# A change to a kernel

A Trainium2 kernel in raw Bass. Each change is traced through the code before it is run; then its result is given, and at the end why.

## The inputs

The reference program's inputs, by name, type and shape:

~~~text
x: float32 [8, 128, 128]
cond_512: float32 [8, 64]
L0_cond_W_dec: float32 [64, 3870]
L0_cond_b_dec: float32 [3870]
L0_cond_V: float32 [30, 128]
L0_ffn_q_w: float32 [128, 128]
L0_ffn_q_b: float32 [128]
L0_ffn_k_w: float32 [128, 64]
L0_ffn_k_b: float32 [64]
L0_ffn_v_w: float32 [128, 64]
L0_ffn_v_b: float32 [64]
L0_ffn_o_w: float32 [128, 128]
L0_ffn_o_b: float32 [128]
L0_ffn_router_w: float32 [128, 8]
L0_ffn_router_b: float32 [8]
L0_ffn_w1: float32 [8, 128, 256]
L0_ffn_b1: float32 [8, 256]
L0_ffn_w2: float32 [8, 256, 128]
L0_ffn_b2: float32 [8, 128]
L1_cond_k_aff_w: float32 [128, 64]
L1_cond_k_aff_b: float32 [128]
L1_cond_k_w: float32 [128, 128]
L1_cond_k_b: float32 [128]
L1_cond_o_aff_w: float32 [128, 64]
L1_cond_o_aff_b: float32 [128]
L1_cond_o_w: float32 [128, 128]
L1_cond_o_b: float32 [128]
L1_ffn_router_w: float32 [8, 128]
L1_ffn_w1: float32 [8, 128, 512]
L1_ffn_w2: float32 [8, 512, 128]
~~~

## The kernel

This version passes the check below. Parts that the changes do not touch are left out, as marked.

~~~python
from contextlib import ExitStack
import concourse.bass as bass
from concourse import mybir
BATCH, SEQ, D = 8, 128, 128
TOK = BATCH * SEQ
HALF = 512
HALVES = TOK // HALF
PER_HALF = HALF // SEQ
COND = 64
RANK = 30
HEADS, KPH = 16, 4
GROUPS = HEADS // 4
E = 8
CHUNKS = (256 // 128, 512 // 128)
H1, D1 = 16, D // 16
NEAR = H1 // 2 + 1
MOE_SCALE = 0.3
DEMOD_EPS = 1e-8
TOP_EPS = 1e-8
F32 = mybir.dt.float32
FR = mybir.dt.float32r
F16 = mybir.dt.float16
ALU = mybir.AluOpType
ACT = mybir.ActivationFunctionType
AX = mybir.AxisListType
def columns(*fields):
    at, found = 0, {}
    for name, width in fields:
        found[name] = (at, at + width)
        at += width
    return found, at
ROWS = 32
COND_AT, COND_W = columns(("cond", ROWS), ("ubias", 128), ("kaff", D), ("oaff", D), ("wdec", ROWS * D))
QKV = 3 * HEADS * KPH
PROJ_AT, PROJ_W = columns(("vt", 128), ("w", QKV), ("bias", QKV), ("one", 1), ("mq", 1), ("mk", 1), ("vrep", 128), ("ident", 128))
CONST_AT, CONST_W = columns(
    ("ident", 128), ("wk", D), ("wk_t", D), ("wo_t", D), ("kb", D), ("ow", GROUPS * D), ("rw0", E), ("rw1", E),
    ("rb", BATCH * E), ("rank", BATCH * E), ("b1", E * CHUNKS[0]), ("ob0", 1), ("ob1", 1))
JOBS = [(layer, e, half) for layer in range(2) for e in range(E) for half in range(HALVES)]
CHUNK_LIST = [(j, fc) for j, (layer, _, _) in enumerate(JOBS) for fc in range(CHUNKS[layer])]
FIRST_CHUNK = {j: c for c, (j, fc) in enumerate(CHUNK_LIST) if fc == 0}
END_CHUNK = {j: c + 1 for c, (j, fc) in enumerate(CHUNK_LIST)}
JOBS_PER_LAYER = E * HALVES
WARM_UP = 14
LAG = 2
def program(nc, cond_pack, proj_pack, x_t, const_pack, sel_pack, w_layer0, w_layer1, out):
    with ExitStack() as ctx:
        def sb(name, shape, dt=F32):
            return ctx.enter_context(nc.sbuf_tensor(name, shape, dt))
        def sem(name):
            return ctx.enter_context(nc.semaphore(name))
        bank = [ctx.enter_context(nc.psum_tensor(f"bank{i}", [128, 512], F32)) for i in range(8)]
        early = sb("early", [128, COND_W])
        condp = early[0:COND + 1, :]
        ao = early[:, 0:GROUPS * TOK].rearrange("p (g n) -> p g n", g=GROUPS)
        projp = sb("projp", [128, PROJ_W])
# ... lines 57 to 59 left out
        const = sb("const", [128, CONST_W])
        selp = sb("selp", [16, E * 128 + 128])
        raw = sb("raw", [128, 2, 1024])
        def C(name):
            a, b = CONST_AT[name]
            return const[:, a:b]
        def PP(name):
            a, b = PROJ_AT[name]
            return projp[:, a:b]
        def CP(name):
            a, b = COND_AT[name]
            return condp[:, a:b]
        ones32 = sb("ones32", [128, 32])
        eps = sb("eps", [128, 1])
        ident16 = sb("ident16", [128, 128], F16)
        sel = sb("sel", [16, E * 128], FR)
        probs = sb("probs", [128, 2, 4, 512])
        urows = probs[:, 0, 0:2, :].rearrange("p a b -> p (a b)")
        urep = sb("urep", [128, BATCH, 4, ROWS])
        ubias = sb("ubias", [128, 8])
        wfull = sb("wfull", [128, QKV])
        wc = sb("wc", [128, QKV], FR)
        wst = sb("wst", [128, 2, 512], FR)
        vst = sb("vst", [128, 128], FR)
        ts = sb("ts", [128, TOK], FR)
        hi16 = sb("hi16", [128, 2, 512], F16)
        kop = sb("kop", [128, GROUPS, TOK], F16)
        val = sb("val", [128, BATCH, 512])
        qop = sb("qop", [128, 2, 512], F16)
        negm = sb("negm", [128, 2, GROUPS, 128], F16)
        rz = sb("rz", [128, 512])
        newton = sb("newton", [128, 512])
# ... lines 92 to 110 left out
        wmod = sb("wmod", [128, BATCH, D])
        kx2 = val[:, 0:4, :].rearrange("p a b -> p (a b)").rearrange("p (b c) -> p b c", b=BATCH)
        gram = val[:, 4:6, :].rearrange("p t (s h) -> p t s h", s=H1)
        amat = val[:, 6:8, :].rearrange("p i (t s h) -> p i t s h", t=2, s=H1)
        dots = early[:, 0:2 * NEAR * D]
        att_t = early[:, 2 * NEAR * D:2 * NEAR * D + 2 * SEQ].rearrange("p (i c) -> p i c", i=2)
        diag = probs[:, 0, 0:2, :].rearrange("p a b -> p (a b)").rearrange("p (b c) -> p b c", b=BATCH)
        prod = probs[:, :, :, :].rearrange("p i a b -> p i (a b)")
        small = sb("small", [128, 2, 2, 2, H1])
        def view(t, first, dims):
            a = t[:, ...] if not isinstance(t, bass.AP) else t
            return bass.AP(tensor=a.tensor, offset=a.offset + first, ap=[list(a.ap[0]), *[list(x) for x in dims]])
        ld_proj, ld_cond, ld_x, ld_const = sem("ld_proj"), sem("ld_cond"), sem("ld_x"), sem("ld_const")
        ld_w = [sem("ld_w_even"), sem("ld_w_odd")]
        stored = sem("stored")
        zeros_made, consts_made = sem("zeros_made"), sem("consts_made")
        wstack_mm, wstack_done = sem("wstack_mm"), sem("wstack_done")
        u_mm, u_rows, u_tr, u_done = sem("u_mm"), sem("u_rows"), sem("u_tr"), sem("u_done")
        style_mm, ubias_done, style_done = sem("style_mm"), sem("ubias_done"), sem("style_done")
        demod_mm, demod_read, diag_done = sem("demod_mm"), sem("demod_read"), sem("diag_done")
        wmod_mm, wmod_done, wsq_done, val_clear = sem("wmod_mm"), sem("wmod_done"), sem("wsq_done"), sem("val_clear")
        t_mm, t_hi, t_done = sem("t_mm"), sem("t_hi"), sem("t_done")
        proj_mm, k_hi, k_done, v_done, hs_done = sem("proj_mm"), sem("k_hi"), sem("k_done"), sem("v_done"), sem("hs_done")
        q_mm, q_hi, s1_mm, mx_done = sem("q_mm"), sem("q_hi"), sem("s1_mm"), sem("mx_done")
        negm_mm, q_done, s2_mm, exp_done = sem("negm_mm"), sem("q_done"), sem("s2_mm"), sem("exp_done")
        av_mm, log_done, inv_done, ao_done = sem("av_mm"), sem("log_done"), sem("inv_done"), sem("ao_done")
        mo_mm, mo_done, mo_split = sem("mo_mm"), sem("mo_done"), sem("mo_split")
        rt_mm, rt_sub, rt_exp, parts_done = sem("rt_mm"), sem("rt_sub"), sem("rt_exp"), sem("parts_done")
        parts_tr, comb_done, b2_mm, acc_init = sem("parts_tr"), sem("comb_done"), sem("b2_mm"), sem("acc_init")
        w_done, h_mm, gelu_done, hi_done, lo_done, y_mm = (
            sem("w_done"), sem("h_mm"), sem("gelu_done"), sem("hi_done"), sem("lo_done"), sem("y_mm"))
        cb_mm, cb_read, weighted_done, acc_done, x1_done = (
            sem("cb_mm"), sem("cb_read"), sem("weighted_done"), sem("acc_done"), sem("x1_done"))
        kx_dup = sem("kx_dup")
        kx_mm, kx_done, sub_done, soft_exp, a_done, prod_near, prod_far = (
            sem("kx_mm"), sem("kx_done"), sem("sub_done"), sem("soft_exp"), sem("a_done"), sem("prod_near"), sem("prod_far"))
        att_mm, att_read = sem("att_mm"), sem("att_read")
        out_done, mo_tile, mo_tile_read, acc_zero = sem("out_done"), sem("mo_tile"), sem("mo_tile_read"), sem("acc_zero")
        dve_chain, pool_chain = sem("dve_chain"), sem("pool_chain")
        block = ctx.enter_context(nc.Block())
        def weight_slot(k):
            return 512 * (k % 6) if k < E else 1024 * ((k - E + 1) % 3)
        def slot_free(k):
            if k < E:
                return k - 6 if k >= 6 else None
            return {0: 3, 1: 5, 2: 7}.get(k - E, k - 3)
        UNITS = [(kind, half, i) for half in range(HALVES)
                 for kind, n in (("k", GROUPS), ("v", half), ("hs", 1)) for i in range(n)]
        PROJ_BANKS = [3, 4, 5, 6, 7]
        def unit_free(u):
            kind = UNITS[u][0]
            n = sum(1 for x in UNITS[:u + 1] if x[0] == kind)
            return {"k": k_done, "v": v_done, "hs": hs_done}[kind], n
        @block.sync
        def _(sp):
            sp.dma_start(condp, cond_pack[:]).then_inc(ld_cond, 16)
            sp.dma_start(projp[:], proj_pack[:]).then_inc(ld_proj, 16)
            sp.dma_start(xT[:], x_t[:]).then_inc(ld_x, 16)
            sp.dma_start(const[:], const_pack[:]).then_inc(ld_const, 16)
            sp.dma_start(selp[:], sel_pack[:]).then_inc(ld_const, 16)
            for k in range(2 * E):
                if k >= 2:
                    sp.wait_ge(w_done, k - 1)
                layer, e = divmod(k, E)
                w = (w_layer0, w_layer1)[layer]
                width = 2 * CHUNKS[layer] * 128
                sp.dma_start(raw[:, k % 2, 0:width], w[:, e, :]).then_inc(ld_w[k % 2], 16)
            for half in range(HALVES):
                sp.wait_ge(out_done, half + 1)
                sp.dma_start(out[:, half * HALF:(half + 1) * HALF],
                             xhs[:, half * HALF:(half + 1) * HALF]).then_inc(stored, 16)
            sp.wait_ge(stored, 16 * HALVES)
        @block.tensor
        def _(pe):
            def mm(dst, lhs, rhs, start=True, stop=True, **kw):
                return nc.tensor.matmul(dst, lhs, rhs, start=start, stop=stop, **kw)
            pe.wait_ge(zeros_made, 1)
            for _ in range(WARM_UP):
                mm(bank[7][:], negm[:, 0, 0, :], negm[:, 0, :, :].rearrange("p g t -> p (g t)"))
            pe.wait_ge(ld_cond, 16)
            a = COND_AT["wdec"][0]
            for n in range(2):
                for c in range(4):
                    m = mm(bank[1 + n][32 * c:32 * c + 32, :], CP("cond"),
                           condp[:, a + D * (8 * c + 4 * n):a + D * (8 * c + 4 * n + 4)], tile_position=(0, 32 * c))
                m.then_inc(u_mm, 1)
            cond = CP("cond")[:, 0:BATCH]
            mm(bank[0][:, 0:8], CP("ubias"), cond)
            mm(bank[0][:, 8:16], CP("kaff"), cond)
            mm(bank[0][:, 16:24], CP("oaff"), cond).then_inc(style_mm, 1)
            pe.wait_ge(ld_proj, 16)
            mm(bank[3][:, 0:QKV], PP("vt"), PP("w")).then_inc(wstack_mm, 1)
            pe.wait_ge(u_rows, 2)
            for k in range(8):
                nc.tensor.transpose(bank[4 + k // 4][:, 128 * (k % 4):128 * (k % 4 + 1)],
                                    urows[:, 128 * k:128 * (k + 1)], PP("ident")).then_inc(u_tr, 1)
            pe.wait_ge(u_done, 1)
            pe.wait_ge(ld_x, 16)
            for b in range(BATCH):
                m = mm(bank[1 + b // PER_HALF][:, SEQ * (b % PER_HALF):SEQ * (b % PER_HALF + 1)],
                       urep[:, b, :, :].rearrange("p a b -> p (a b)"), xT[:, SEQ * b:SEQ * (b + 1)])
                if b % PER_HALF == PER_HALF - 1:
                    m.then_inc(t_mm, 1)
            pe.wait_ge(wstack_done, 1)
            for u, (kind, half, i) in enumerate(UNITS):
                if u == 0 or UNITS[u - 1][1] != half:
                    pe.wait_ge(t_done, half + 1)
                if u >= len(PROJ_BANKS):
                    pe.wait_ge(*unit_free(u - len(PROJ_BANKS)))
                dst = bank[PROJ_BANKS[u % len(PROJ_BANKS)]]
# ... lines 221 to 229 left out
            def queries(b):
                if b >= 2:
                    pe.wait_ge(q_done, b - 1)
                for G in range(GROUPS):
                    m = mm(bank[1 + b % 2][:, 128 * G:128 * (G + 1)], wst[:, 0, 128 * G:128 * (G + 1)],
                           ts[:, SEQ * b:SEQ * (b + 1)], start=G == 0, stop=False, skip_group_check=True)
                m.then_inc(q_mm, 1)
            def first_scores(b, r):
                if b >= 1:
                    pe.wait_ge(exp_done, 4 * (b - 1) + r + 1)
                rows = slice(32 * r, 32 * r + 8)
                for G in range(GROUPS):
                    m = mm(bank[3 + r][:, 128 * G:128 * (G + 1)], hi16[rows, b % 2, 128 * G:128 * (G + 1)],
                           kop[rows, G, SEQ * b:SEQ * (b + 1)], tile_position=(32 * r, 0))
                m.then_inc(s1_mm, 1)
# ... lines 245 to 250 left out
            def minus_max(b):
                pe.wait_ge(mx_done, 4 * (b + 1))
                for G in range(GROUPS):
                    m = mm(bank[1 + b % 2][:, 128 * G:128 * (G + 1)], negm[:, b % 2, G, :], ident16[:],
                           start=False, stop=G == GROUPS - 1, skip_group_check=True)
                m.then_inc(negm_mm, 1)
            def sums(b, G):
                cols = slice(128 * G, 128 * (G + 1))
                for r in range(4):
                    h = 4 * G + r
                    mm(bank[7][32 * r:32 * r + 32, cols], val[:, b, 32 * h:32 * h + 32],
                       probs[:, b % 2, r, cols], tile_position=(0, 32 * r))
                for r in range(4):
                    m = mm(bank[0][32 * r:32 * r + 32, cols], ones32[:],
                           probs[:, b % 2, r, cols], tile_position=(0, 32 * r))
                if G == GROUPS - 1:
                    m.then_inc(av_mm, 1)
            def output_projection(half):
                pe.wait_ge(ao_done, PER_HALF * (half + 1))
                for G in range(GROUPS):
                    a = CONST_AT["ow"][0] + D * G
                    m = mm(bank[1 + half][:], const[:, a:a + D], ao[:, G, half * HALF:(half + 1) * HALF],
                           start=G == 0, stop=G == GROUPS - 1)
                m.then_inc(mo_mm, 1)
            minus_max(0)
            for b in range(BATCH):
                if b + 1 < BATCH:
                    queries(b + 1)
                pe.wait_ge(q_done, b + 1)
                for r in range(4):
                    rows = slice(32 * r, 32 * r + 32)
                    for G in range(GROUPS):
                        m = mm(bank[3 + r][:, 128 * G:128 * (G + 1)], kop[rows, G, SEQ * b:SEQ * (b + 1)],
                               qop[rows, b % 2, 128 * G:128 * (G + 1)], tile_position=(32 * r, 0))
                    m.then_inc(s2_mm, 1)
                if b + 1 < BATCH:
                    pe.wait_ge(q_hi, b + 2)
                if b + 1 < BATCH:
                    for r in range(4):
                        first_scores(b + 1, r)
                if b >= 1:
                    pe.wait_ge(ao_done, b)
                else:
                    pe.wait_ge(v_done, 1)
                pe.wait_ge(exp_done, 4 * (b + 1))
                sums(b, 0)
                sums(b, 1)
                sums(b, 2)
# ... lines 299 to 309 left out
            def route(layer):
# ... lines 311 to 327 left out
                for half in range(HALVES):
                    for t in range(PER_HALF):
                        m = nc.tensor.transpose(bank[(0, 7)[half]][0:16, 128 * t:128 * (t + 1)],
                                                parts[:, half * PER_HALF + t, :].bitcast(F32), C("ident"))
                    m.then_inc(parts_tr, 1)
                if layer == 0:
                    for half in range(HALVES):
                        pe.wait_ge(comb_done, half + 1)
                        mm(bank[(0, 7)[half]][:], selp[:, E * 128:], comb_t[:, half, :].bitcast(F32)).then_inc(b2_mm, 1)
            def slots(k, first, count):
                base = weight_slot(k) + 128 * first
                return slice(base, base + 128 * count)
            def first_product(c):
                j, fc = CHUNK_LIST[c]
                layer, e, half = JOBS[j]
                k = layer * E + e
                if fc == 0:
                    if j >= 2:
                        pe.wait_ge(cb_read, j - 1)
                    mm(bank[5 + j % 2][:], sel[:, 128 * e:128 * (e + 1)], comb_t[:, half, :]).then_inc(cb_mm, 1)
                    pe.wait_ge(w_done, k + 1)
                if c >= 3:
                    pe.wait_ge(gelu_done, c - 2)
                tokens = slice(half * HALF, (half + 1) * HALF)
                at = slots(k, fc, 1)
                dst = bank[1 + c % 3][:]
                if layer == 0 and c < 2:
                    pe.wait_ge(mo_done, HALVES)
                mm(dst, w_hi[:, at], mo_hi[:, tokens], stop=False)
                mm(dst, w_hi[:, at], mo_lo[:, tokens], start=False, stop=False)
                mm(dst, w_lo[:, at], mo_hi[:, tokens], start=False).then_inc(h_mm, 1)
# ... lines 359 to 364 left out
                    pe.wait_ge(weighted_done, j - 1)
                pe.wait_ge(lo_done, c + 1)
                at = slots(k, n + fc, 1)
                dst = bank[(4, 7)[j % 2]][:]
                mm(dst, w_hi[:, at], g_hi[:, c % 3, :], start=fc == 0, stop=False)
                mm(dst, w_hi[:, at], g_lo[:, c % 3, :], start=False, stop=False)
                mm(dst, w_lo[:, at], g_hi[:, c % 3, :], start=False, stop=fc == n - 1).then_inc(y_mm, 1)
            def experts(layer):
                first, end = FIRST_CHUNK[layer * JOBS_PER_LAYER], END_CHUNK[(layer + 1) * JOBS_PER_LAYER - 1]
                pe.wait_ge(mo_split, HALVES * (layer + 1))
                pe.wait_ge(comb_done, HALVES * (layer + 1))
                pe.wait_ge(wmod_done, 1)
                for c in range(first, end + LAG):
                    if c < end:
                        first_product(c)
                    if c - LAG >= first:
                        second_product(c - LAG)
            route(0)
            experts(0)
            for half in range(HALVES):
                pe.wait_ge(x1_done, half + 1)
                if half == 0:
                    pe.wait_ge(wmod_done, 1)
                for b in range(half * PER_HALF, (half + 1) * PER_HALF):
                    m = mm(bank[1 + half][:, SEQ * (b % PER_HALF):SEQ * (b % PER_HALF + 1)],
                           x1[:, SEQ * b:SEQ * (b + 1)], wmod[:, b, :])
                m.then_inc(kx_mm, 1)
            def output(b):
                pe.wait_ge(att_read, b + 1)
                if b >= 2:
                    pe.wait_ge(mo_tile_read, b - 1)
                mm(bank[5 + b % 2][:, 0:SEQ], C("wo_t"), att_t[:, b % 2, :]).then_inc(mo_tile, 1)
            for b in range(BATCH):
# ... lines 398 to 400 left out
                for s in range(H1):
                    if s == NEAR:
                        pe.wait_ge(prod_far, b + 1)
                    m = mm(bank[3 + b % 2][:, 0:128], prod[:, b % 2, 128 * s:128 * (s + 1)], C("ident"),
                           start=s == 0, stop=s == H1 - 1)
                m.then_inc(att_mm, 1)
                if b >= 1:
                    output(b - 1)
            output(BATCH - 1)
            route(1)
            experts(1)
        @block.scalar
        def _(act):
            def activate(dst, src, func, **kw):
                return nc.scalar.activation(dst, src, func, **kw)
            act.wait_ge(u_mm, 2)
            activate(urows[:, 512:1024], bank[2][:], ACT.Copy).then_inc(u_rows, 1)
            act.wait_ge(ubias_done, 1)
            for b in range(BATCH):
                if b % PER_HALF == 0:
                    act.wait_ge(t_mm, b // PER_HALF + 1)
                activate(ts[:, SEQ * b:SEQ * (b + 1)],
                         bank[1 + b // PER_HALF][:, SEQ * (b % PER_HALF):SEQ * (b % PER_HALF + 1)],
                         ACT.Identity, bias=ubias[:, b:b + 1]).then_inc(t_hi, 1)
            nk = 0
            for u, (kind, half, i) in enumerate(UNITS):
                src = bank[PROJ_BANKS[u % len(PROJ_BANKS)]][:]
                if kind == "hs":
                    continue
                act.wait_ge(proj_mm, u + 1)
                if kind == "k":
                    if nk >= 2:
                        act.wait_ge(k_done, nk - 1)
                    activate(hi16[:, nk % 2, :], src, ACT.Copy).then_inc(k_hi, 1)
                    nk += 1
                else:
                    act.wait_ge(val_clear, 1)
                    activate(val[:].rearrange("p b (h c) -> p (b h) c", h=HEADS)[:, :, 0:KPH],
                             src.rearrange("p (n c) -> p n c", c=KPH), ACT.Copy).then_inc(v_done, 1)
            def query_parts(b):
                act.wait_ge(q_mm, b + 1)
                if b < 2:
                    act.wait_ge(k_done, GROUPS * HALVES)
                else:
                    act.wait_ge(q_done, b - 1)
                activate(hi16[:, b % 2, :], bank[1 + b % 2][:], ACT.Copy).then_inc(q_hi, 1)
            def inverse_sums(b):
                act.wait_ge(av_mm, b + 1)
                if b >= 1:
                    act.wait_ge(ao_done, b)
                activate(rz[:], bank[0][:], ACT.Ln).then_inc(log_done, 1)
                act.wait_ge(log_done, b + 1)
                activate(rz[:], rz[:], ACT.Exp, scale=-1.0).then_inc(inv_done, 1)
            nc.scalar.preload_act_table_set("natural_log_exp_and_others")
            query_parts(0)
            for b in range(BATCH):
                if b + 1 < BATCH:
                    query_parts(b + 1)
                if b >= 1:
                    inverse_sums(b - 1)
                for r in range(4):
                    act.wait_ge(s2_mm, 4 * b + r + 1)
                    if b >= 2 and r == 0:
                        act.wait_ge(av_mm, b - 1)
                    activate(probs[:, b % 2, r, :], bank[3 + r][:], ACT.Exp,
                             scale=float(KPH) ** -0.5).then_inc(exp_done, 1)
            inverse_sums(BATCH - 1)
            def soft(q):
                act.wait_ge(sub_done, q + 1)
                pair = amat[:, q % 2, :, :, :].rearrange("p t s h -> p (t s h)")
                activate(pair, pair, ACT.Exp, scale=float(D1) ** -0.5).then_inc(soft_exp, 1)
            def block_output(b):
                act.wait_ge(mo_tile, b + 1)
                activate(mo[:, SEQ * b:SEQ * (b + 1)], bank[5 + b % 2][:, 0:SEQ],
                         ACT.Identity, scale=demod[:, 1, b:b + 1], bias=C("ob1")).then_inc(mo_tile_read, 1)
            def routing(layer):
                act.wait_ge(rt_sub, layer + 1)
                activate(rt[:, 1, :, :], rt[:, 0, :, :], ACT.Exp).then_inc(rt_exp, 1)
            def experts(layer):
                for c in range(FIRST_CHUNK[layer * JOBS_PER_LAYER], END_CHUNK[(layer + 1) * JOBS_PER_LAYER - 1]):
                    j, fc = CHUNK_LIST[c]
                    _, e, half = JOBS[j]
                    act.wait_ge(h_mm, c + 1)
                    if c >= 3:
                        act.wait_ge(lo_done, c - 2)
                    if layer == 0:
                        a = CONST_AT["b1"][0] + CHUNKS[0] * e + fc
                        activate(g[:, c % 3, :], bank[1 + c % 3][:], ACT.Gelu, bias=const[:, a:a + 1]).then_inc(gelu_done, 1)
                    else:
                        activate(g[:, c % 3, :], bank[1 + c % 3][:], ACT.Gelu).then_inc(gelu_done, 1)
                    act.wait_ge(gelu_done, c + 1)
                    if c >= 3:
                        act.wait_ge(y_mm, c - 2)
                    activate(g_hi[:, c % 3, :], g[:, c % 3, :], ACT.Copy).then_inc(hi_done, 1)
                    if fc == 0:
                        act.wait_ge(cb_mm, j + 1)
                        if j >= 2:
                            act.wait_ge(weighted_done, j - 1)
                        activate(cbs[:, j % 2, :], bank[5 + j % 2][:], ACT.Copy).then_inc(cb_read, 1)
            for half in range(HALVES):
                act.wait_ge(mo_mm, half + 1)
                activate(mo[:, half * HALF:(half + 1) * HALF], bank[1 + half][:], ACT.Identity,
                         bias=C("ob0")).then_inc(mo_done, 1)
            act.wait_ge(demod_mm, 1)
            activate(demod[:].rearrange("p w b -> p (w b)"), bank[3][:, 0:2 * BATCH], ACT.Sqrt, bias=eps[:]).then_inc(demod_read, 1)
            routing(0)
            act.wait_ge(wmod_mm, 1)
            for b in range(BATCH):
                ins = activate(wmod[:, b, :], bank[5 + b // PER_HALF][:, SEQ * (b % PER_HALF):SEQ * (b % PER_HALF + 1)],
                               ACT.Copy, scale=style[:, 0, b:b + 1])
            ins.then_inc(wmod_done, 1)
            experts(0)
            for half in range(HALVES):
                act.wait_ge(kx_done, half + 1)
                rows = kx2[:, half * PER_HALF:(half + 1) * PER_HALF, :]
                activate(rows[:, :, 128:256], rows[:, :, 0:128], ACT.Copy).then_inc(kx_dup, 1)
                if half == 0:
                    soft(0)
            for b in range(BATCH):
                if b % 2 == 0 and b + 2 < BATCH:
                    soft(b // 2 + 1)
                act.wait_ge(att_mm, b + 1)
                if b >= 2:
                    act.wait_ge(mo_tile, b - 1)
                activate(att_t[:, b % 2, :], bank[3 + b % 2][:, 0:128], ACT.Copy,
                         scale=style[:, 1, b:b + 1]).then_inc(att_read, 1)
                if b >= 1:
                    block_output(b - 1)
            block_output(BATCH - 1)
            routing(1)
            experts(1)
        @block.vector
        def _(dve):
            v = nc.vector
            linked = [0]
            def link(ins):
                ins.then_inc(dve_chain, 1)
                linked[0] += 1
                dve.wait_ge(dve_chain, linked[0])
            v.memset(negm[:], 0.0).then_inc(zeros_made, 1)
            v.memset(ones32[:], 1.0)
            link(v.memset(wst[:].bitcast(F32), 0.0))
            dve.wait_ge(u_mm, 1)
            v.tensor_copy(urows[:, 0:512], bank[1][:]).then_inc(u_rows, 1)
            dve.wait_ge(ld_proj, 16)
            dve.wait_ge(wstack_mm, 1)
            link(v.tensor_tensor(wfull[:], bank[3][:, 0:QKV], PP("bias"), ALU.add))
            dve.wait_ge(u_tr, 8)
            for blk in range(4):
                for n in range(2):
                    ins = v.tensor_copy(urep[:, :, blk, :].rearrange("p b (c k) -> p b c k", c=4)[:, :, :, 4 * n:4 * n + 4],
                                        view(bank[4 + n], 0, [[1, BATCH], [32, 4], [128, 4]]))
            ins.then_inc(u_done, 1)
            v.tensor_copy(ubias[:], bank[0][:, 0:8]).then_inc(ubias_done, 1)
            link(v.tensor_copy(style[:].rearrange("p w b -> p (w b)"), bank[0][:, 8:24]))
            v.tensor_tensor(style2[:], style[:], style[:], ALU.mult).then_inc(style_done, 1)
            v.tensor_copy(wc[:], wfull[:])
            link(v.tensor_copy(vst[:], PP("vrep")))
            for rows in (slice(32, 64), slice(96, 128)):
                v.tensor_tensor(vst[rows, :], PP("vrep")[rows, :], vst[rows, :].bitcast(F32), ALU.subtract)
                ins = v.tensor_tensor(wc[rows, :], wfull[rows, :], wc[rows, :].bitcast(F32), ALU.subtract)
            link(ins)
            for w in range(2):
                v.tensor_copy(view(wst[:, w, :], 0, [[32, HEADS], [4, 4], [1, KPH]]),
                              view(wc[:], 64 * w, [[KPH, HEADS], [0, 4], [1, KPH]]).bitcast(F32))
            v.tensor_copy(view(wst[:, 1, :], 16, [[32, HEADS]]), PP("one").to_broadcast([128, HEADS])).then_inc(wstack_done, 1)
            for b in range(BATCH):
                dve.wait_ge(t_hi, PER_HALF * (b // PER_HALF + 1))
                cols = slice(SEQ * b, SEQ * (b + 1))
                ins = v.scalar_tensor_tensor(
                    ts[64:128, cols], bank[1 + b // PER_HALF][64:128, SEQ * (b % PER_HALF):SEQ * (b % PER_HALF + 1)],
                    ubias[64:128, b:b + 1], ts[64:128, cols].bitcast(F32), ALU.add, ALU.subtract)
                if b % PER_HALF == PER_HALF - 1:
                    ins.then_inc(t_done, 1)
            nk = 0
            for u, (kind, half, i) in enumerate(UNITS):
                src = bank[PROJ_BANKS[u % len(PROJ_BANKS)]][:]
                tokens = slice(half * HALF, (half + 1) * HALF)
                if kind == "k":
                    nk += 1
                    dve.wait_ge(k_hi, nk)
                    v.scalar_tensor_tensor(kop[:, i, tokens], hi16[:, (nk - 1) % 2, :], PP("mk"), src,
                                           ALU.mult, ALU.add).then_inc(k_done, 1)
                elif kind == "hs":
                    dve.wait_ge(proj_mm, u + 1)
                    v.tensor_tensor(xhs[:, tokens], src, xT[:, tokens], ALU.add).then_inc(hs_done, 1)
            dve.wait_ge(ld_const, 32)
            v.memset(eps[:], DEMOD_EPS)
            v.tensor_copy(sel[:], selp[:, 0:E * 128])
            v.tensor_copy(ident16[:], C("ident")).then_inc(consts_made, 1)
            def normalise(b):
                dve.wait_ge(inv_done, b + 1)
                link(v.tensor_tensor(newton[:], bank[0][:], rz[:], ALU.mult))
                link(v.scalar_tensor_tensor(newton[:], newton[:], 2.0, rz[:], ALU.subtract, ALU.mult))
                v.scalar_tensor_tensor(ao[:, :, SEQ * b:SEQ * (b + 1)], bank[7][:].rearrange("p (g s) -> p g s", g=GROUPS),
                                       -1.0, newton[:].rearrange("p (g s) -> p g s", g=GROUPS),
                                       ALU.mult, ALU.mult).then_inc(ao_done, 1)
            for b in range(BATCH):
                for r in range(4):
                    dve.wait_ge(s1_mm, 4 * b + r + 1)
                    if b >= 2 and r == 0:
                        dve.wait_ge(negm_mm, b - 1)
                    v.tensor_reduce(negm[:, b % 2, :, 32 * r + 16:32 * r + 17],
                                    bank[3 + r][:].rearrange("p (g t) -> p g t", g=GROUPS),
                                    AX.X, ALU.max, negate=True).then_inc(mx_done, 1)
                dve.wait_ge(negm_mm, b + 1)
                dve.wait_ge(q_hi, b + 1)
                v.scalar_tensor_tensor(qop[:, b % 2, :], hi16[:, b % 2, :], PP("mq"), bank[1 + b % 2][:],
                                       ALU.mult, ALU.add).then_inc(q_done, 1)
                if b >= 1:
                    normalise(b - 1)
            normalise(BATCH - 1)
            dve.wait_ge(demod_read, 1)
            link(v.reciprocal(demod[:], demod[:]))
            for b in range(BATCH):
                ins = v.tensor_scalar(diag[:, b, :], C("ident"), demod[:, 0, b:b + 1], None, ALU.mult)
            ins.then_inc(diag_done, 1)
            def split_output(layer):
                for half in range(HALVES):
                    tokens = slice(half * HALF, (half + 1) * HALF)
                    if layer == 0:
                        dve.wait_ge(mo_done, half + 1)
                    else:
                        dve.wait_ge(mo_tile_read, PER_HALF * (half + 1))
                    link(v.tensor_copy(mo_hi[:, tokens], mo[:, tokens]))
                    v.tensor_tensor(mo_lo[:, tokens], mo[:, tokens], mo_hi[:, tokens].bitcast(F32),
                                    ALU.subtract).then_inc(mo_split, 1)
# ... lines 628 to 633 left out
                def pick(dst, values, largest):
                    link(v.tensor_tensor(key, values, largest.to_broadcast(wide), ALU.is_equal))
                    link(v.tensor_tensor(key, key, rank, ALU.mult))
                    link(v.tensor_reduce(most, key, AX.X, ALU.max))
                    link(v.tensor_tensor(dst, key, most.to_broadcast(wide), ALU.is_equal))
# ... lines 639 to 669 left out
            def weigh(j):
                dve.wait_ge(y_mm, END_CHUNK[j])
                dve.wait_ge(cb_read, j + 1)
                if j >= 2:
                    dve.wait_ge(acc_done, j - 1)
                v.tensor_tensor(weighted[:, j % 2, :], bank[(4, 7)[j % 2]][:], cbs[:, j % 2, :],
                                ALU.mult).then_inc(weighted_done, 1)
            def experts(layer):
                first, end = FIRST_CHUNK[layer * JOBS_PER_LAYER], END_CHUNK[(layer + 1) * JOBS_PER_LAYER - 1]
                for c in range(first, end + LAG):
                    if c < end:
                        dve.wait_ge(hi_done, c + 1)
                        if c >= 3:
                            dve.wait_ge(y_mm, c - 2)
                        v.tensor_tensor(g_lo[:, c % 3, :], g[:, c % 3, :], g_hi[:, c % 3, :].bitcast(F32),
                                        ALU.subtract).then_inc(lo_done, 1)
                    d = c - LAG
                    if first <= d and END_CHUNK[CHUNK_LIST[d][0]] == d + 1:
                        weigh(CHUNK_LIST[d][0])
# ... lines 689 to 696 left out
            def keys(half):
                dve.wait_ge(kx_mm, half + 1)
                v.tensor_tensor(kx2[:, half * PER_HALF:(half + 1) * PER_HALF, 0:128],
                                bank[1 + half][:].rearrange("p (t c) -> p t c", t=PER_HALF),
                                view(C("kb"), 0, [[0, PER_HALF], [1, 128]]), ALU.add).then_inc(kx_done, 1)
            def scores(q):
                i = q % 2
                pair = kx2[:, 2 * q:2 * q + 2, :]
                dve.wait_ge(kx_dup, q // 2 + 1)
                link(v.tensor_tensor(dots.rearrange("p (t s c) -> p t s c", t=2, s=NEAR),
                                     view(pair, 0, [[256, 2], [0, NEAR], [1, 128]]),
                                     view(pair, 0, [[256, 2], [D1, NEAR], [1, 128]]), ALU.mult))
                link(v.tensor_reduce(gram[:, :, 0:NEAR, 0:H1],
                                     dots.rearrange("p (t s h d) -> p t s h d", t=2, s=NEAR, h=H1), AX.X, ALU.add))
                link(v.tensor_copy(gram[:, :, 1:H1 // 2, H1:2 * H1], gram[:, :, 1:H1 // 2, 0:H1]))
                link(v.tensor_copy(gram[:, :, NEAR:H1, 0:H1],
                                   view(gram[:], 2 * H1 + H1 - 1, [[2 * H1 * H1, 2], [2 * H1 - 1, H1 // 2 - 1], [1, H1]])))
                link(v.tensor_reduce(small[:, i, 0, :, :], gram[:, :, :, 0:H1].rearrange("p t s h -> p t h s"),
                                     AX.X, ALU.max))
                if q >= 2:
                    dve.wait_ge(prod_far, 2 * q - 2)
                v.tensor_tensor(amat[:, i, :, :, :], gram[:, :, :, 0:H1],
                                view(small[:, i, 0, :, :], 0, [[H1, 2], [0, H1], [1, H1]]),
                                ALU.subtract).then_inc(sub_done, 1)
            def weights(q):
# ... lines 722 to 726 left out
                v.tensor_tensor(amat[:, i, :, :, :], amat[:, i, :, :, :],
                                view(small[:, i, 1, :, :], 0, [[H1, 2], [0, H1], [1, H1]]), ALU.mult).then_inc(a_done, 1)
                dve.wait_ge(a_done, q + 1)
                for b in (2 * q, 2 * q + 1):
                    if b >= 2:
                        dve.wait_ge(att_mm, b - 1)
                    v.tensor_tensor(prod[:, b % 2, 0:NEAR * 128].rearrange("p (s h d) -> p s h d", s=NEAR, h=H1),
                                    view(amat[:, i, b % 2, :, :], 0, [[H1, NEAR], [1, H1], [0, D1]]),
                                    view(kx2[:, b, :], 0, [[D1, NEAR], [D1, H1], [1, D1]]), ALU.mult).then_inc(prod_near, 1)
            keys(0)
            scores(0)
# ... lines 738 to 750 left out
        def _(pool):
            p = nc.gpsimd
            p.memset(val[:], 0.0).then_inc(val_clear, 1)
            def split_weights(k):
                if k >= 2 * E:
                    return
                width = 2 * CHUNKS[k // E] * 128
                pool.wait_ge(ld_w[k % 2], 16 * (k // 2 + 1))
                if slot_free(k) is not None:
                    pool.wait_ge(y_mm, END_CHUNK[slot_free(k) * HALVES + HALVES - 1])
                at = slice(weight_slot(k), weight_slot(k) + width)
                p.tensor_copy(w_hi[:, at], raw[:, k % 2, 0:width]).then_inc(pool_chain, 1)
                pool.wait_ge(pool_chain, k + 1)
                p.tensor_tensor(w_lo[:, at], raw[:, k % 2, 0:width], w_hi[:, at].bitcast(F32),
                                ALU.subtract).then_inc(w_done, 1)
            def accumulate(j):
                half = JOBS[j][2]
                tokens = slice(half * HALF, (half + 1) * HALF)
                pool.wait_ge(weighted_done, j + 1)
                if j >= 1:
                    pool.wait_ge(acc_done, j)
                p.tensor_tensor(acc[:, tokens], acc[:, tokens], weighted[:, j % 2, :], ALU.add).then_inc(acc_done, 1)
            def layer_of_experts(layer):
                for e in range(E):
                    k = layer * E + e
                    if layer == 0 and e in (1, 2, 4, 6):
                        split_weights({1: 6, 2: 7, 4: 8, 6: 9}[e])
                    elif layer == 1:
                        split_weights(k + 2)
                    for half in range(HALVES):
                        accumulate(k * HALVES + half)
            for k in range(6):
                split_weights(k)
                if k == 0:
                    pool.wait_ge(ld_const, 32)
                    for w, name in enumerate(("wk_t", "wo_t")):
                        p.tensor_tensor(wsq[:, w, :], C(name), C(name), ALU.mult).then_inc(wsq_done, 1)
            pool.wait_ge(acc_init, HALVES)
            layer_of_experts(0)
            pool.wait_ge(x1_done, HALVES)
            p.memset(acc[:], 0.0).then_inc(acc_zero, 1)
            for b in range(BATCH):
                i = b % 2
                pool.wait_ge(a_done, b // 2 + 1)
                if b >= 2:
                    pool.wait_ge(att_mm, b - 1)
                p.tensor_tensor(prod[:, i, NEAR * 128:].rearrange("p (s h d) -> p s h d", s=H1 - NEAR, h=H1),
                                view(amat[:, b // 2 % 2, b % 2, :, :], H1 * NEAR, [[H1, H1 - NEAR], [1, H1], [0, D1]]),
                                view(kx2[:, b, :], D1 * (H1 - 1), [[-D1, H1 - NEAR], [D1, H1], [1, D1]]),
                                ALU.mult).then_inc(prod_far, 1)
            pool.wait_ge(acc_zero, 1)
            layer_of_experts(1)
def kernel(**inputs):
# ... lines 804 to 807 left out
    f32 = np.float32
    cond = np.zeros((COND + 1, ROWS), f32)
    cond[:COND, :BATCH] = t["cond_512"].T
    cond[COND, :BATCH] = 1.0
    wdec = np.concatenate([t["L0_cond_W_dec"], t["L0_cond_b_dec"][None]], 0).reshape(COND + 1, D + 1, RANK)
    ubias = np.zeros((COND + 1, 4, 32), f32)
    ubias[:, :, :RANK] = wdec[:, D, None, :]
    ubias[COND, :, RANK] = 1.0
    kaff = np.concatenate([t["L1_cond_k_aff_w"].T, t["L1_cond_k_aff_b"][None]], 0)
    oaff = np.concatenate([t["L1_cond_o_aff_w"].T, t["L1_cond_o_aff_b"][None]], 0)
    by_rank = np.zeros((COND + 1, ROWS, D), f32)
    by_rank[:, :RANK] = wdec[:, :D].transpose(0, 2, 1)
    cond_pack = np.concatenate([cond, ubias.reshape(COND + 1, 128), kaff, oaff, by_rank.reshape(COND + 1, ROWS * D)], 1)
    V = t["L0_cond_V"]
# ... lines 822 to 824 left out
    def first_columns(q):
        return q.reshape(-1, HEADS, 2 * KPH)[:, :, :KPH].reshape(-1, HEADS * KPH)
# ... lines 827 to 840 left out
    rank = np.tile(np.arange(E, 0, -1).astype(f32), (128, BATCH))
    const_pack = np.concatenate([
        np.eye(128, dtype=f32), t["L1_cond_k_w"], t["L1_cond_k_w"].T, t["L1_cond_o_w"].T,
        np.tile(t["L1_cond_k_b"], (128, 1)), ow.reshape(128, GROUPS * D),
        t["L0_ffn_router_w"], t["L1_ffn_router_w"].T, np.tile(t["L0_ffn_router_b"], (128, BATCH)), rank,
        t["L0_ffn_b1"].reshape(E * CHUNKS[0], 128).T, t["L0_ffn_o_b"][:, None], t["L1_cond_o_b"][:, None]], 1)
    sel = np.zeros((2, E, E, 128), f32)
    for e in range(E):
        sel[:, e, e] = 1.0
    sel_pack = np.concatenate([sel.reshape(16, E * 128), np.tile(t["L0_ffn_b2"], (2, 1))], 1)
    def expert_weights(w1, w2, chunks):
        return np.concatenate([w1.transpose(1, 0, 2), w2.reshape(E, chunks, 128, D).transpose(2, 0, 1, 3)
                               .reshape(128, E, chunks * D)], 2)
# ... lines 854 to 861 left out
    for name, a in arrays.items():
        a = np.ascontiguousarray(a)
        feed[f"in_{name}"] = a
        args.append(nc.dram_tensor(f"in_{name}", a.shape, mybir.dt.from_np(a.dtype), kind="ExternalInput").ap())
    args.append(nc.dram_tensor("out_t", (D, TOK), F32, kind="ExternalOutput").ap())
# ... lines 867 to 870 left out
~~~

## The check

Each version is built for the chip and then run in the instruction-level simulator with its race detector on. The run must end, and the outputs must be finite and agree with the reference within bounds. A version can fail by a data race, a semaphore race, a deadlock, NaN or inf, wrong values, a read of memory that it has not written, or a refusal by the build. The simulator fills memory that was never written with NaN and refuses most reads of bytes that still belong to an earlier tile.

## Change 1, to the kernel above

~~~diff
--- before.py
+++ after.py
@@ -41,6 +41,7 @@
 FIRST_CHUNK = {j: c for c, (j, fc) in enumerate(CHUNK_LIST) if fc == 0}
 END_CHUNK = {j: c + 1 for c, (j, fc) in enumerate(CHUNK_LIST)}
 JOBS_PER_LAYER = E * HALVES
+FILL = (0, 0)
 WARM_UP = 14
 LAG = 2
 def program(nc, cond_pack, proj_pack, x_t, const_pack, sel_pack, w_layer0, w_layer1, out):
@@ -70,6 +71,7 @@
             a, b = COND_AT[name]
             return condp[:, a:b]
         ones32 = sb("ones32", [128, 32])
+        zeros = sb("zeros", [128, 512], F16)
         eps = sb("eps", [128, 1])
         ident16 = sb("ident16", [128, 128], F16)
         sel = sb("sel", [16, E * 128], FR)
@@ -120,12 +122,15 @@
         def view(t, first, dims):
             a = t[:, ...] if not isinstance(t, bass.AP) else t
             return bass.AP(tensor=a.tensor, offset=a.offset + first, ap=[list(a.ap[0]), *[list(x) for x in dims]])
+        def u_copy(blk, n):
+            return (urep[:, :, blk, :].rearrange("p b (c k) -> p b c k", c=4)[:, :, :, 4 * n:4 * n + 4],
+                    view(bank[4 + n], 0, [[1, BATCH], [32, 4], [128, 4]]))
         ld_proj, ld_cond, ld_x, ld_const = sem("ld_proj"), sem("ld_cond"), sem("ld_x"), sem("ld_const")
         ld_w = [sem("ld_w_even"), sem("ld_w_odd")]
         stored = sem("stored")
-        zeros_made, consts_made = sem("zeros_made"), sem("consts_made")
+        zeros_made, consts_made, sel_done = sem("zeros_made"), sem("consts_made"), sem("sel_done")
         wstack_mm, wstack_done = sem("wstack_mm"), sem("wstack_done")
-        u_mm, u_rows, u_tr, u_done = sem("u_mm"), sem("u_rows"), sem("u_tr"), sem("u_done")
+        u_mm, u_rows, u_tr, u_done, u_copied = sem("u_mm"), sem("u_rows"), sem("u_tr"), sem("u_done"), sem("u_copied")
         style_mm, ubias_done, style_done = sem("style_mm"), sem("ubias_done"), sem("style_done")
         demod_mm, demod_read, diag_done = sem("demod_mm"), sem("demod_read"), sem("diag_done")
         wmod_mm, wmod_done, wsq_done, val_clear = sem("wmod_mm"), sem("wmod_done"), sem("wsq_done"), sem("val_clear")
@@ -184,9 +189,11 @@
         def _(pe):
             def mm(dst, lhs, rhs, start=True, stop=True, **kw):
                 return nc.tensor.matmul(dst, lhs, rhs, start=start, stop=stop, **kw)
+            def keep_warm(n, free_bank):
+                for _ in range(n):
+                    mm(free_bank[:], zeros[:, 0:128], zeros[:])
             pe.wait_ge(zeros_made, 1)
-            for _ in range(WARM_UP):
-                mm(bank[7][:], negm[:, 0, 0, :], negm[:, 0, :, :].rearrange("p g t -> p (g t)"))
+            keep_warm(WARM_UP, bank[7])
             pe.wait_ge(ld_cond, 16)
             a = COND_AT["wdec"][0]
             for n in range(2):
@@ -205,6 +212,7 @@
                 nc.tensor.transpose(bank[4 + k // 4][:, 128 * (k % 4):128 * (k % 4 + 1)],
                                     urows[:, 128 * k:128 * (k + 1)], PP("ident")).then_inc(u_tr, 1)
             pe.wait_ge(u_done, 1)
+            pe.wait_ge(u_copied, 1)
             pe.wait_ge(ld_x, 16)
             for b in range(BATCH):
                 m = mm(bank[1 + b // PER_HALF][:, SEQ * (b % PER_HALF):SEQ * (b % PER_HALF + 1)],
@@ -267,6 +275,7 @@
                     m.then_inc(av_mm, 1)
             def output_projection(half):
                 pe.wait_ge(ao_done, PER_HALF * (half + 1))
+                pe.wait_ge(ld_const, 32)
                 for G in range(GROUPS):
                     a = CONST_AT["ow"][0] + D * G
                     m = mm(bank[1 + half][:], const[:, a:a + D], ao[:, G, half * HALF:(half + 1) * HALF],
@@ -276,6 +285,7 @@
             for b in range(BATCH):
                 if b + 1 < BATCH:
                     queries(b + 1)
+                    keep_warm(FILL[1], bank[3 + 0])
                 pe.wait_ge(q_done, b + 1)
                 for r in range(4):
                     rows = slice(32 * r, 32 * r + 32)
@@ -283,6 +293,7 @@
                         m = mm(bank[3 + r][:, 128 * G:128 * (G + 1)], kop[rows, G, SEQ * b:SEQ * (b + 1)],
                                qop[rows, b % 2, 128 * G:128 * (G + 1)], tile_position=(32 * r, 0))
                     m.then_inc(s2_mm, 1)
+                keep_warm(FILL[0], bank[1 + b % 2])
                 if b + 1 < BATCH:
                     pe.wait_ge(q_hi, b + 2)
                 if b + 1 < BATCH:
@@ -374,6 +385,7 @@
                 pe.wait_ge(mo_split, HALVES * (layer + 1))
                 pe.wait_ge(comb_done, HALVES * (layer + 1))
                 pe.wait_ge(wmod_done, 1)
+                pe.wait_ge(sel_done, 1)
                 for c in range(first, end + LAG):
                     if c < end:
                         first_product(c)
@@ -413,8 +425,13 @@
         def _(act):
             def activate(dst, src, func, **kw):
                 return nc.scalar.activation(dst, src, func, **kw)
+            nc.scalar.preload_act_table_set("natural_log_exp_and_others")
             act.wait_ge(u_mm, 2)
             activate(urows[:, 512:1024], bank[2][:], ACT.Copy).then_inc(u_rows, 1)
+            act.wait_ge(u_tr, 8)
+            for blk in range(4):
+                ins = activate(*u_copy(blk, 1), ACT.Copy)
+            ins.then_inc(u_copied, 1)
             act.wait_ge(ubias_done, 1)
             for b in range(BATCH):
                 if b % PER_HALF == 0:
@@ -451,7 +468,6 @@
                 activate(rz[:], bank[0][:], ACT.Ln).then_inc(log_done, 1)
                 act.wait_ge(log_done, b + 1)
                 activate(rz[:], rz[:], ACT.Exp, scale=-1.0).then_inc(inv_done, 1)
-            nc.scalar.preload_act_table_set("natural_log_exp_and_others")
             query_parts(0)
             for b in range(BATCH):
                 if b + 1 < BATCH:
@@ -537,7 +553,9 @@
                 ins.then_inc(dve_chain, 1)
                 linked[0] += 1
                 dve.wait_ge(dve_chain, linked[0])
-            v.memset(negm[:], 0.0).then_inc(zeros_made, 1)
+            v.memset(zeros[:], 0.0).then_inc(zeros_made, 1)
+            v.memset(negm[:], 0.0)
+            v.memset(eps[:], DEMOD_EPS)
             v.memset(ones32[:], 1.0)
             link(v.memset(wst[:].bitcast(F32), 0.0))
             dve.wait_ge(u_mm, 1)
@@ -545,12 +563,12 @@
             dve.wait_ge(ld_proj, 16)
             dve.wait_ge(wstack_mm, 1)
             link(v.tensor_tensor(wfull[:], bank[3][:, 0:QKV], PP("bias"), ALU.add))
+            v.tensor_copy(ident16[:], PP("ident")).then_inc(consts_made, 1)
             dve.wait_ge(u_tr, 8)
             for blk in range(4):
-                for n in range(2):
-                    ins = v.tensor_copy(urep[:, :, blk, :].rearrange("p b (c k) -> p b c k", c=4)[:, :, :, 4 * n:4 * n + 4],
-                                        view(bank[4 + n], 0, [[1, BATCH], [32, 4], [128, 4]]))
+                ins = v.tensor_copy(*u_copy(blk, 0))
             ins.then_inc(u_done, 1)
+            dve.wait_ge(style_mm, 1)
             v.tensor_copy(ubias[:], bank[0][:, 0:8]).then_inc(ubias_done, 1)
             link(v.tensor_copy(style[:].rearrange("p w b -> p (w b)"), bank[0][:, 8:24]))
             v.tensor_tensor(style2[:], style[:], style[:], ALU.mult).then_inc(style_done, 1)
@@ -584,10 +602,6 @@
                 elif kind == "hs":
                     dve.wait_ge(proj_mm, u + 1)
                     v.tensor_tensor(xhs[:, tokens], src, xT[:, tokens], ALU.add).then_inc(hs_done, 1)
-            dve.wait_ge(ld_const, 32)
-            v.memset(eps[:], DEMOD_EPS)
-            v.tensor_copy(sel[:], selp[:, 0:E * 128])
-            v.tensor_copy(ident16[:], C("ident")).then_inc(consts_made, 1)
             def normalise(b):
                 dve.wait_ge(inv_done, b + 1)
                 link(v.tensor_tensor(newton[:], bank[0][:], rz[:], ALU.mult))
@@ -609,6 +623,8 @@
                                        ALU.mult, ALU.add).then_inc(q_done, 1)
                 if b >= 1:
                     normalise(b - 1)
+            dve.wait_ge(ld_const, 32)
+            v.tensor_copy(sel[:], selp[:, 0:E * 128]).then_inc(sel_done, 1)
             normalise(BATCH - 1)
             dve.wait_ge(demod_read, 1)
             link(v.reciprocal(demod[:], demod[:]))
~~~

### Trace

1. Hunks in order.
- `FILL = (0, 0)`: new constant.
- `zeros`, [128, 512] F16: 1024 bytes per partition.
- `u_copy(blk, n)`: returns a `urep` slice and a view of `bank[4 + n]`.
- New semaphores `sel_done`, `u_copied`.
- `keep_warm`: warm-up reads `zeros` in place of `negm`, into bank 7.
- PE waits `u_copied` after `u_done`.
- `output_projection` waits `ld_const` 32.
- Two `keep_warm(FILL[..], ..)` calls, banks 3 and 1 + b % 2.
- PE `experts` waits `sel_done`.
- ACT: table preload moved first; four copies of bank 5 into `urep`, then `u_copied`.
- DVE: `zeros`, `negm`, `eps` memsets first; `zeros_made` moves to `zeros`.
- DVE: `ident16` now from `PP("ident")`, with `consts_made` early; `urep` copies only for n = 0; wait on `style_mm`.
- DVE: the old block with `ld_const` 32, `eps`, `sel`, `ident16` removed; `ld_const` 32 and `sel` go before `normalise(7)`.

2. Warm-up. `v.memset(zeros[:], 0.0).then_inc(zeros_made, 1)`; PE waits `zeros_made` 1, then issues 14 matmuls with stationary [128,128] and moving [128,512], both F16, into one 2 KiB bank. `zeros` has no other writer. The operands have the dtype and widths of the old `negm` ones. With `FILL = (0, 0)` both later calls run `range(0)` and emit nothing, so banks 1 to 3 gain no write.

3. Does `negm` lose an order? Its memset has no increment now. PE first reads it in `minus_max(0)` after `mx_done` 4, from DVE reductions much later. Between memset and reductions stands `link(v.memset(wst...))`, whose wait needs a DVE instruction issued after the memset to complete. VectorE is strict FIFO by the Trainium skill's page on PSUM, so the zeros have landed before the first reduction writes rows 16, 48, 80 and 112.

4. `eps` is written before the same link. ACT reads it in the Sqrt, after `ubias_done` 1 earlier on its own queue; that comes from a DVE copy issued past the link's wait. The write precedes the read. `ones32` keeps its place before the link.

5. The split of the `urep` copy. PE transposes k = 0..3 into bank 4 and k = 4..7 into bank 5, each incrementing `u_tr`. DVE and ACT both wait `u_tr` 8, the full count. DVE reads bank 4 only, ACT bank 5 only: no shared bank. Writes: each group of eight columns (c, k) is cut 0:4 for DVE and 4:8 for ACT, for blk 0..3; the sets are disjoint 16-byte runs. The shape is [128, 8, 4, 4] on both sides, three free dims; bank view offset max 7 + 96 + 384 = 487, under 512. ScalarE reads PSUM and writes SBUF legally. The last copy on each engine carries the increment, and each queue is FIFO, so 1 means four copies done.

6. Readers and reuse. PE waits `u_done` 1 and `u_copied` 1 before the `urep` matmuls. Banks 4 and 5 are next written by units 1 and 2, later on PE, hence after both. ACT's `urows` write from bank 2 is unmoved.

7. Can this part deadlock? ACT: `u_mm` 2, `u_rows`, `u_tr` 8, `u_copied`, `ubias_done`. DVE: `u_mm` 1, `u_rows`, `wstack_mm`, `u_tr` 8, `u_done`, `style_mm` 1, `ubias_done`. PE posts `u_mm`, `style_mm` and `wstack_mm` before waiting `u_rows` 2, then posts `u_tr`, then waits the two copies. No cycle. `style_mm` rises once, and the wait asks for 1.

8. Table preload. It sits first on ACT; what follows until `inverse_sums` is Copy, Identity, Exp and Ln. The Trainium skill's ScalarE page puts exp and ln in that set and the cheap functions in every set. Sqrt and Gelu come after it as before, with the build placing their loads.

9. `ident16` from `PP("ident")`. DVE has waited `ld_proj` 16, and PE already transposes `urows` with that field, so it is the identity. PE's read in `minus_max` follows `mx_done`, later on DVE, so it is written whatever waits on `consts_made`.

10. The removed `ld_const` wait: who leaned on it? PE `output_projection` now waits 32 itself, covering `const` and `selp` (two DMAs of 16). PE code after it, with `C("ident")`, `selp`, `C("wo_t")`, inherits that. ACT's `ob0` follows `mo_mm`, posted past that wait; `b1` and `ob1` are later. DVE's `diag` follows its own moved wait. Pool waits for itself. PE work on `wsq` or `diag` in left-out lines depends on producers that waited for `ld_const`.

11. `sel`: written by DVE before `normalise(7)`, then `sel_done`. PE waits `sel_done` 1 in `experts`, before `first_product` reads it. The DVE wait on `ld_const` needs only SP loads issued with no wait before them, so it cannot block.

12. Moving `consts_made` drops what it used to imply: it stood after the last `xhs` add. UNITS has 5 entries for half 0 and 6 for half 1; unit 10, `hs`, lies in bank 3. `first_scores(0, 0)` writes bank 3. Is DVE's read of unit 10 finished then? `q_hi` 1 implies `k_done` 8, but DVE issues the add after the eighth `k`. Only `hs_done` 2, or the old `consts_made`, orders it. The call for b = 0 and its waits lie in left-out lines 245–250. `hs_done` exists, and `unit_free` hands it out, so a direct wait there is possible; the printed lines do not decide this. It stays an open risk, a PSUM race if those lines rely on `consts_made`.

13. The other first writes of that phase: banks 4, 5, 6 were read by ACT and DVE for units 6, 7, 8, covered by `k_done` 8. Bank 7's unit 9 is covered by `v_done` 1 in the b = 0 sums. Bank 1 for `queries` was read for `ts`, and PE waited `t_done` 2. None leaned on `consts_made`.

14. Weighing: no printed line shows a fault. The riskiest new access is the pair of engines filling `urep`, closed by `pe.wait_ge(u_copied, 1)` beside `u_done`; the moved `sel` is closed by `ld_const` 32 and `sel_done`. The residual doubt is bank 3 at `first_scores(0, 0)`, behind unseen lines. The forecast is a pass; if it fails, a data race there would be expected first.

Verdict before the run: it passes the check (chance of passing: 75 in 100).

### Result

The version passed the check.

## Why change 1 passed

A near version failed with a data race:

~~~text
PsumBankConflict: PSUM bank conflict (core 0): Activation READ(bank4) and the earlier DVE READ(bank4) both use PSUM bank 4, partitions 0-31, and nothing orders them: the earlier instruction is DVE instruction #11 and engine Activation is only synchronized with DVE instructions through #6.
Prior Instruction I-2918 : DVE TensorCopy out=[dt.float32@urep_set+32:[[1024, 128], [128, 8], [8, 4], [1, 4]]] in=[dt.float32@bank4_set:[[512, 128], [1, 8], [32, 4], [128, 4]]] 
[cut]
~~~

From that version to this one:

~~~diff
--- before.py
+++ after.py
@@ -42,5 +42,5 @@
 END_CHUNK = {j: c + 1 for c, (j, fc) in enumerate(CHUNK_LIST)}
 JOBS_PER_LAYER = E * HALVES
-FILL = (1, 1)
+FILL = (0, 0)
 WARM_UP = 14
 LAG = 2
@@ -276,4 +276,5 @@
             def output_projection(half):
                 pe.wait_ge(ao_done, PER_HALF * (half + 1))
+                pe.wait_ge(ld_const, 32)
                 for G in range(GROUPS):
                     a = CONST_AT["ow"][0] + D * G
@@ -429,7 +430,6 @@
             activate(urows[:, 512:1024], bank[2][:], ACT.Copy).then_inc(u_rows, 1)
             act.wait_ge(u_tr, 8)
-            for blk in range(2, 4):
-                for n in range(2):
-                    ins = activate(*u_copy(blk, n), ACT.Copy)
+            for blk in range(4):
+                ins = activate(*u_copy(blk, 1), ACT.Copy)
             ins.then_inc(u_copied, 1)
             act.wait_ge(ubias_done, 1)
@@ -566,7 +566,6 @@
             v.tensor_copy(ident16[:], PP("ident")).then_inc(consts_made, 1)
             dve.wait_ge(u_tr, 8)
-            for blk in range(2):
-                for n in range(2):
-                    ins = v.tensor_copy(*u_copy(blk, n))
+            for blk in range(4):
+                ins = v.tensor_copy(*u_copy(blk, 0))
             ins.then_inc(u_done, 1)
             dve.wait_ge(style_mm, 1)
~~~

The easiest place to break was the split of the eight `urep` copies between two engines. Before its copies each stream waits on `u_tr` 8, and nothing orders the copies of one engine against those of the other. `u_copy(blk, n)` takes its source from `view(bank[4 + n], ...)`, so the bank depends on `n` alone and not on `blk`. The passing version splits by `n`: ACT runs `u_copy(blk, 1)` on bank 5, DVE runs `u_copy(blk, 0)` on bank 4, four copies each. They share no bank, and their `urep` columns are disjoint.

The near version split by `blk`: DVE took 0 and 1, ACT took 2 and 3, each with both values of `n`. Both engines then read banks 4 and 5. The message names `Activation READ(bank4)` against an earlier `DVE READ(bank4)`; the DVE output at `urep_set+32` is `blk` 1, `n` 0. The cut text does not show which ACT copy, likely `blk` 2, `n` 0.

The rule comes from the message and from the Trainium skill's PSUM page: two engines on one bank and quadrant at once collide, reads against reads included. By that page the near version would also collide on trn2 if the reads overlapped (not run). In the kernel before the change, DVE alone made all eight copies.

The trace in hindsight. The forecast was right. Step 5 decided it: "DVE reads bank 4 only, ACT bank 5 only: no shared bank". Step 14 credits `pe.wait_ge(u_copied, 1)`, which orders the later matmuls; it does not keep the two readers apart.

Step 3 is false in "the first reduction writes rows 16, 48, 80 and 112". The reductions write index `32 * r + 16` of the last free dimension on all partitions, and the first, `r` = 0, writes only index 16; 48, 80 and 112 come from the other three.

Step 12's doubt over bank 3 at `first_scores(0, 0)` rested on left-out lines. The pass shows that the checker found that read ordered, not by which wait. Step 10 also leans on left-out lines for `wsq` and `diag`.

To carry over. When PSUM-reading copies are divided between ScalarE and VectorE, work out which bank each copy's source lies in and check that no bank and quadrant falls to both engines unordered, even when all accesses are reads.
